# A change to a kernel

A Trainium2 kernel in Tile for eight cores. Each change is traced through the code before it is run; then its result is given, and at the end why.

## The inputs

From the reference program:

~~~python
kernel_name = 'mk_conv_attn_hybrid_d2_conv_nchw128_c48a10'
~~~

The reference program's inputs, by name, type and shape, before any split over the cores:

~~~text
x: bfloat16 [4, 128, 64, 64]
L0_conv_norm_w: bfloat16 [128]
L0_conv_norm_b: bfloat16 [128]
L0_conv_Wq: bfloat16 [128, 128]
L0_conv_bq: bfloat16 [128]
L0_conv_Wk: bfloat16 [128, 128]
L0_conv_bk: bfloat16 [128]
L0_conv_Wv: bfloat16 [128, 128]
L0_conv_bv: bfloat16 [128]
L0_conv_Wo: bfloat16 [128, 128]
L0_conv_bo: bfloat16 [128]
L1_attn_W_kv: bfloat16 [2048, 128]
L1_attn_q_proj: bfloat16 [8, 128]
L1_ffn_router_w: bfloat16 [128, 8]
L1_ffn_router_b: bfloat16 [8]
L1_ffn_expert_w: bfloat16 [8, 128, 128]
L1_ffn_expert_b: bfloat16 [8, 128]
~~~

## The kernel

This version passes the check below.

~~~python
import contextlib
import ml_dtypes
import numpy as np
import concourse.bass as bass
from concourse import mybir
ACT = mybir.ActivationFunctionType
OP = mybir.AluOpType
AX = mybir.AxisListType
BF = mybir.dt.bfloat16
F32 = mybir.dt.float32
U32 = mybir.dt.uint32
I32 = mybir.dt.int32
GROUPS = [list(range(8))]
C = 128
GROUP_UNITS = [[0, 1, 2], [3]]
BIG = 1.0e30
PB = 9
LIMIT = 3500.0
def input_shard_spec():
    return {"x": (("core_a", "core_b"), None, None, None)}
def const_tables():
    ident = np.eye(128, dtype=np.float32)
    gmat = np.kron(np.eye(32, dtype=np.float32), np.full((4, 4), 0.25, np.float32))
    hm = np.zeros((128, 8), np.float32)
    for j in range(4):
        for k in range(8):
            hm[32 * j + k, k] = 1.0
    first = np.ones((128, 128), np.float32)
    first[:, 0:96:12] = 0.0
    first[:, 96:128:4] = 0.0
    iota = np.tile(np.arange(8, dtype=np.float32), (128, 1))
    f = np.concatenate([ident, gmat, iota, first], axis=1)
    up = np.triu(np.ones((128, 128), np.float32))
    sel = np.zeros((128, 8, 128), np.float32)
    for e in range(8):
        sel[e, e, :] = 1.0
    b = np.concatenate([ident, up, 8.0 * up, np.full((128, 128), 8.0, np.float32), sel.reshape(128, 1024), hm], axis=1)
    pm = np.zeros((8, 128, 4, 8), np.float32)
    for p in range(8):
        for r in range(8):
            same = r // 2 == p // 2
            cur = same and p % 2 == 1 and r % 2 == 0
            pm[p, :, 0, r] = 1.0 if same else 0.0
            pm[p, :, 1, r] = 1.0 if cur else 0.0
            pm[p, :, 2, r] = 0.0 if same else -BIG
            pm[p, :, 3, r] = 0.0 if cur else -BIG
    return f, b.astype(ml_dtypes.bfloat16), pm.reshape(8 * 128, 32)
def kernel(tc, ins, outs):
    nc = tc.nc
    out = outs[0].rearrange("b c h w -> c b (h w)")
    x = ins["x"].rearrange("b c h w -> c (b h w)")
    ftab, btab, ptab = const_tables()
    ftab_d = nc.inline_tensor(ftab, name="ftab")
    btab_d = nc.inline_tensor(btab, name="btab")
    ptab_d = nc.inline_tensor(ptab, name="ptab")
    with (
        tc.tile_pool(name="const", bufs=1) as cp,
        tc.tile_pool(name="work", bufs=2) as wp,
        tc.tile_pool(name="psum", bufs=1, space=bass.MemoryType.PSUM) as pp,
    ):
        main = contextlib.ExitStack()
        main.enter_context(tc.block(schedule_with_timeline_sim=True))
        def ps_w(dt=F32):
            return pp.tile([128, 512], dt, name="w", tag="w", bufs=2)
        def ps_s():
            return pp.tile([128, 2, 512], F32, name="s", tag="s", bufs=2)
        def ps_o(k, dt=F32):
            return pp.tile([128, 512], dt, name="o%d" % k, tag="o%d" % k, bufs=1)
        xk = cp.tile([128, 4096], BF, name="xk")
        xq = cp.tile([128, 2048], BF, name="xq")
        for i in range(4):
            nc.sync.dma_start(xk[:, i * 1024:(i + 1) * 1024], x[:, i * 1024:(i + 1) * 1024])
        wq, wk, wv, wo = [cp.tile([128, 128], BF, name=n) for n in ("wq", "wk", "wv", "wo")]
        ft = cp.tile([128, 392], F32, name="ft")
        bt = cp.tile([128, 4 * 128 + 1024 + 8], BF, name="bt")
        nc.scalar.dma_start(bt[:, 0:128], btab_d[:, 0:128])
        for t, n in ((wq, "Wq"), (wk, "Wk"), (wv, "Wv"), (wo, "Wo")):
            nc.scalar.dma_start(t[:], ins["L0_conv_" + n][:, :])
        nc.scalar.dma_start(ft[:], ftab_d[:, :])
        idf, gmat, iota, first = ft[:, 0:128], ft[:, 128:256], ft[:, 256:264], ft[:, 264:392]
        idb, triu, tri8, ones8 = (bt[:, 128 * i:128 * i + 128] for i in range(4))
        sel = bt[:, 512:1536].rearrange("p (e f) -> p e f", e=8)
        hmask = bt[:, 1536:1544]
        vecs_b = cp.tile([128, 8], BF, name="vecs_b")
        cols = ("norm_w", "norm_b", "bq", "bv")
        for i, n in enumerate(cols):
            nc.sync.dma_start(vecs_b[:, i:i + 1], ins["L0_conv_" + n].rearrange("(p o) -> p o", o=1))
        bo_r = cp.tile([1, 128], BF, name="bo_r")
        nc.sync.dma_start(bo_r[:], ins["L0_conv_bo"].rearrange("(o p) -> o p", o=1))
        pid = nc.sync.partition_id()
        nc.sync.dma_start(xq[:, 0:512], x[:, bass.ds((pid % 2) * 1536, 512)])
        nc.sync.dma_start(bt[:, 128:1544], btab_d[:, 128:1544])
        nc.sync.dma_start(xq[:, 512:1536], x[:, bass.ds((pid % 2) * 1536 + 512, 1024)])
        nc.sync.dma_start(xq[:, 1536:2048], x[:, bass.ds((pid % 2) * 512 + 3072, 512)])
        pm = cp.tile([128, 4, 8], F32, name="pm")
        nc.sync.dma_start(pm[:].rearrange("p a b -> p (a b)"), ptab_d[bass.ds(pid * 128, 128), :])
        wkv = wp.tile([128, 8, 2, 128], BF, name="wkv", tag="ks", bufs=3)
        nc.sync.dma_start(wkv[:], ins["L1_attn_W_kv"].rearrange("(h d k) c -> d h k c", h=8, k=2))
        qp = cp.tile([8, 128], BF, name="qp")
        nc.sync.dma_start(qp[:], ins["L1_attn_q_proj"][:, :])
        rw_b = cp.tile([128, 8], BF, name="rw_b")
        nc.sync.dma_start(rw_b[:], ins["L1_ffn_router_w"][:, :])
        rb_b = cp.tile([128, 8], BF, name="rb_b")
        nc.sync.dma_start(rb_b[:], ins["L1_ffn_router_b"].rearrange("(o e) -> o e", o=1).broadcast_to([128, 8]))
        ew = cp.tile([128, 8, 128], BF, name="ew")
        nc.sync.dma_start(ew[:], ins["L1_ffn_expert_w"].rearrange("e d c -> d e c"))
        eb = cp.tile([8, 128], BF, name="eb")
        nc.sync.dma_start(eb[:], ins["L1_ffn_expert_b"][:, :])
        nhalf = cp.tile([128, 4], F32, name="nhalf")
        nc.vector.memset(nhalf[:], -0.5)
        ones1 = cp.tile([1, 128], BF, name="ones1")
        nc.vector.memset(ones1[:], 1.0)
        vecs = cp.tile([128, 8], F32, name="vecs")
        nc.vector.tensor_copy(vecs[:, 0:4], vecs_b[:, 0:4])
        nw, nb_ = vecs[:, 0:1], vecs[:, 1:2]
        zero = cp.tile([128, 640], BF, name="zero")
        nc.gpsimd.memset(zero[:], 0.0)
        def warm_up(n):
            wu = ps_s()
            for i in range(n):
                nc.tensor.matmul(wu[:, i % 2, :], lhsT=zero[:, 0:128], rhs=zero[:, 128:640], start=True, stop=True)
        warm_up(8)
        wT = cp.tile([128, 3, 128], BF, name="wT")
        tp = ps_w(BF)
        for i, w in enumerate((wq, wk, wv)):
            nc.tensor.transpose(tp[:, i * 128:(i + 1) * 128], w[:], idb)
        nc.scalar.copy(wT[:].rearrange("p a b -> p (a b)"), tp[:, 0:384])
        SC = 128.0 ** -0.5
        mp = ps_w()
        nc.tensor.matmul(mp[:, 0:128], lhsT=wT[:, 0, :], rhs=wT[:, 1, :], start=True, stop=True)
        nc.tensor.matmul(mp[:, 128:256], lhsT=wT[:, 2, :], rhs=wo[:], start=True, stop=True)
        msb = cp.tile([128, 128], F32, name="msb")
        wvo = cp.tile([128, 128], F32, name="wvo")
        nc.scalar.copy(msb[:], mp[:, 0:128])
        nc.scalar.copy(wvo[:], mp[:, 128:256])
        st = cp.tile([128, 8, 6], F32, name="st")
        for i in range(8):
            nc.vector.bn_stats(st[:, i, :], xk[:, i * 512:(i + 1) * 512])
        mv = cp.tile([128, 2], F32, name="mv")
        nc.vector.bn_aggr(mv[:], st[:].rearrange("p a b -> p (a b)"))
        m2 = cp.tile([128, 2], F32, name="m2")
        nc.vector.tensor_copy(m2[:, 0:1], mv[:, 0:1])
        nc.vector.scalar_tensor_tensor(out=m2[:, 1:2], in0=mv[:, 0:1], scalar=mv[:, 0:1], in1=mv[:, 1:2], op0=OP.mult, op1=OP.add)
        gps = ps_w()
        nc.tensor.matmul(gps[:, 0:2], lhsT=gmat, rhs=m2[:], start=True, stop=True)
        gs = cp.tile([128, 8], F32, name="gs")
        nc.vector.tensor_copy(gs[:, 0:2], gps[:, 0:2])
        nc.vector.tensor_tensor(out=gs[:, 2:3], in0=gs[:, 0:1], in1=gs[:, 0:1], op=OP.mult)
        nc.vector.scalar_tensor_tensor(out=gs[:, 3:4], in0=gs[:, 1:2], scalar=1e-5, in1=gs[:, 2:3], op0=OP.add, op1=OP.subtract)
        nc.gpsimd.tensor_tensor(out=gs[:, 4:5], in0=gs[:, 3:4], in1=nhalf[:, 0:1], op=OP.pow)
        av = cp.tile([128, 4], F32, name="av")
        nc.vector.tensor_tensor(out=av[:, 0:1], in0=gs[:, 4:5], in1=nw, op=OP.mult)
        nc.vector.tensor_tensor(out=av[:, 1:2], in0=gs[:, 0:1], in1=av[:, 0:1], op=OP.mult)
        nc.vector.tensor_tensor(out=av[:, 2:3], in0=nb_, in1=av[:, 1:2], op=OP.subtract)
        a_c, b_c = av[:, 0:1], av[:, 2:3]
        ga = cp.tile([128, 128], BF, name="ga")
        va = cp.tile([128, 128], BF, name="va")
        nc.vector.tensor_scalar(out=ga[:], in0=msb[:], scalar1=a_c, scalar2=SC, op0=OP.mult, op1=OP.mult)
        nc.vector.tensor_scalar(out=va[:], in0=wvo[:], scalar1=a_c, scalar2=None, op0=OP.mult)
        warm_up(8)
        qps = ps_w()
        nc.tensor.matmul(qps[:, 0:1], lhsT=wT[:, 1, :], rhs=vecs_b[:, 2:3], start=True, stop=False)
        nc.tensor.matmul(qps[:, 0:1], lhsT=msb[:], rhs=b_c, start=False, stop=True)
        qb = cp.tile([128, 1], F32, name="qb")
        nc.vector.tensor_scalar(out=qb[:], in0=qps[:, 0:1], scalar1=a_c, scalar2=SC, op0=OP.mult, op1=OP.mult)
        qt = cp.tile([128, 2048], BF, name="qt")
        def make_q(i):
            p = ps_w()
            nc.tensor.matmul(p[:], lhsT=ga[:], rhs=xq[:, i * 512:(i + 1) * 512], start=True, stop=True)
            nc.vector.tensor_scalar(out=qt[:, i * 512:(i + 1) * 512], in0=p[:], scalar1=a_c, scalar2=qb[:], op0=OP.mult, op1=OP.add)
        va_all = cp.tile([128, 32, 130], BF, name="va_all")
        nc.gpsimd.memset(va_all[:, :, 128:129], 1.0)
        def make_v(g):
            p = ps_w()
            for k in range(4):
                nc.tensor.matmul(p[:, k * 128:(k + 1) * 128], lhsT=xk[:, (4 * g + k) * 128:(4 * g + k + 1) * 128], rhs=va[:], start=True, stop=True)
            copy = nc.scalar.copy if g < 3 else nc.vector.tensor_copy
            copy(va_all[:, 4 * g:4 * g + 4, 0:128], p[:].rearrange("p (a b) -> p a b", a=4))
        onec = cp.tile([128, 1], BF, name="onec")
        nc.vector.memset(onec[:], 1.0)
        onem = cp.tile([128, 128], BF, name="onem")
        nc.vector.memset(onem[:], 1.0)
        kn = cp.tile([128, 1], F32, name="kn")
        unsafe = cp.tile([128, 4], F32, name="unsafe")
        sf0 = cp.tile([128, 1], F32, name="sf0")
        early = [True]
        def ps_g(k):
            return ps_o(k) if early[0] else ps_w()
        def key_norms():
            parts = []
            for i in range(8):
                sq = wp.tile([128, 2, 512], BF, name="sq", tag="p", bufs=PB)
                nc.scalar.activation(sq[:, 0, :], xk[:, i * 512:(i + 1) * 512], ACT.Square)
                parts.append(sq[:, 0, :])
            pk = ps_g(0)
            for i, part in enumerate(parts):
                for c in range(4):
                    q = 4 * i + c
                    nc.tensor.matmul(pk[:, q:q + 1], lhsT=part[:, c * 128:(c + 1) * 128], rhs=onec[:], start=True, stop=True)
            m = cp.tile([128, 1], F32, name="kmax")
            nc.vector.tensor_reduce(out=m[:], in_=pk[:, 0:32], axis=AX.X, op=OP.max)
            mb = cp.tile([128, 128], F32, name="kmaxb")
            nc.vector.tensor_copy(mb[:], m[:].broadcast_to([128, 128]))
            pr = ps_g(1)
            nc.tensor.matmul(pr[:, 0:128], lhsT=mb[:], rhs=idf, start=True, stop=True)
            nc.vector.tensor_reduce(out=kn[:], in_=pr[:, 0:128], axis=AX.X, op=OP.max)
        def guard(u):
            q = qt[:, u * 512:(u + 1) * 512]
            sq = wp.tile([128, 2, 512], BF, name="sq", tag="p", bufs=PB)
            nc.vector.tensor_tensor(out=sq[:, 0, :], in0=q, in1=q, op=OP.mult)
            pk = ps_g(0)
            nc.tensor.matmul(pk[:], lhsT=onem[:], rhs=sq[:, 0, :], start=True, stop=True)
            qn = wp.tile([128, 1], F32, name="qn")
            nc.vector.tensor_reduce(out=qn[:], in_=pk[:], axis=AX.X, op=OP.max)
            sf = sf0 if u == 0 else wp.tile([128, 1], F32, name="sf")
            nc.vector.tensor_scalar(out=sf[:], in0=qn[:], scalar1=kn[:], scalar2=LIMIT, op0=OP.mult, op1=OP.is_le)
            if u:
                nc.vector.tensor_scalar(out=q, in0=q, scalar1=sf[:], scalar2=None, op0=OP.mult)
            nc.vector.tensor_scalar(out=unsafe[:, u:u + 1], in0=sf[:], scalar1=-1.0, scalar2=1.0, op0=OP.mult, op1=OP.add)
        make_q(0)
        key_norms()
        guard(0)
        early[0] = False
        for g in range(3):
            make_v(g)
        crow = cp.tile([128, 128], F32, name="crow")
        def make_crow():
            bb = cp.tile([128, 128], F32, name="bb")
            nc.vector.tensor_copy(bb[:], b_c.broadcast_to([128, 128]))
            bvb = cp.tile([128, 128], BF, name="bvb")
            nc.vector.tensor_copy(bvb[:], vecs_b[:, 3:4].broadcast_to([128, 128]))
            cps = ps_w()
            nc.tensor.matmul(cps[:, 0:128], lhsT=bb[:], rhs=wvo[:], start=True, stop=False)
            nc.tensor.matmul(cps[:, 0:128], lhsT=bvb[:], rhs=wo[:], start=False, stop=False)
            nc.tensor.matmul(cps[:, 0:128], lhsT=ones1[:], rhs=bo_r[:], start=False, stop=True)
            nc.vector.tensor_copy(crow[:], cps[:, 0:128])
        t1 = cp.tile([128, 16, 128], F32, name="t1")
        def make_xt(i):
            p = ps_w(BF)
            for k in range(4):
                nc.tensor.transpose(p[:, k * 128:(k + 1) * 128], xq[:, (4 * i + k) * 128:(4 * i + k + 1) * 128], idb)
            nc.vector.tensor_tensor(
                out=t1[:, 4 * i:4 * i + 4, :], in0=p[:].rearrange("p (a b) -> p a b", a=4),
                in1=crow[:].unsqueeze(1).broadcast_to([128, 4, 128]), op=OP.add,
            )
        wkT = cp.tile([128, 8, 128], BF, name="wkT")
        wvT = cp.tile([128, 8, 128], BF, name="wvT")
        qsel = cp.tile([128, 4, 8, 32], BF, name="qsel")
        rbf = cp.tile([128, 8], F32, name="rbf")
        rwf = cp.tile([128, 8], F32, name="rwf")
        nc.gpsimd.memset(qsel[:], 0.0)
        def setup_rest():
            make_crow()
            yield
            for k in range(1, 4):
                make_q(k)
                yield
                guard(k)
                yield
            for k in range(4):
                make_xt(k)
                yield
            for kv, dst in ((0, wkT), (1, wvT)):
                for g in range(2):
                    p = ps_w(BF)
                    for k in range(4):
                        nc.tensor.transpose(p[:, k * 128:(k + 1) * 128], wkv[:, 4 * g + k, kv, :], idb)
                    nc.vector.tensor_scalar(out=dst[:, 4 * g:4 * g + 4, :].rearrange("p a b -> p (a b)"), in0=p[:], scalar1=0.5, scalar2=None, op0=OP.mult)
                    yield
            p = ps_w(BF)
            nc.tensor.transpose(p[:, 0:8], qp[:], idb[0:8, 0:8])
            for u in range(4):
                for i in range(2):
                    nc.vector.tensor_scalar(
                        out=qsel[:, u].rearrange("p (j i) m -> p j i m", i=2)[:, :, i, 2 * (u % 3) + i],
                        in0=p[:, 0:8].rearrange("p (j i) -> p j i", i=2)[:, :, i], scalar1=1.0, scalar2=None, op0=OP.mult,
                    )
            nc.gpsimd.tensor_copy(rbf[:], rb_b[:])
            nc.gpsimd.tensor_copy(rwf[:], rw_b[:])
        r0s = [cp.tile([128, 4, 4, 32], BF, name="r0_%d" % g) for g in range(2)]
        w0s = [cp.tile([128, 4 * len(us), 4, 32], BF, name="w0_%d" % g) for g, us in enumerate(GROUP_UNITS)]
        ptall = cp.tile([128, 16, 128], BF, name="ptall")
        mv2 = cp.tile([128, 16, 2], F32, name="mv2")
        ve2 = cp.tile([128, 16], F32, name="ve2")
        rs2 = cp.tile([128, 16], F32, name="rs2")
        t2bs = {}
        for t in r0s + w0s + [ptall]:
            nc.gpsimd.memset(t[:], 0.0)
        ssbs = [cp.tile([128, 512], F32, name="ssb%d" % g) for g in range(2)]
        ebase = cp.tile([128, 4], F32, name="ebase")
        nc.vector.memset(ebase[:], float(np.e))
        one1 = cp.tile([1, 1], F32, name="one1")
        nc.vector.memset(one1[:], 1.0)
        kss = {}
        vs = cp.tile([128, 16, 1024], BF, name="vs")
        zT1 = cp.tile([128, 4, 512], BF, name="zT1")
        def ln_stats(t, tag):
            s6 = wp.tile([128, 4, 6], F32, name="s6" + tag)
            mvt = wp.tile([128, 4, 2], F32, name="mv" + tag)
            for c in range(4):
                nc.vector.bn_stats(s6[:, c, :], t[:, c, :])
            for c in range(4):
                nc.vector.bn_aggr(mvt[:, c, :], s6[:, c, :])
            ve = wp.tile([128, 4], F32, name="ve" + tag)
            nc.vector.tensor_scalar(out=ve[:], in0=mvt[:, :, 1], scalar1=1e-5, scalar2=None, op0=OP.add)
            rs = wp.tile([128, 4], F32, name="rs" + tag)
            nc.gpsimd.tensor_tensor(out=rs[:], in0=ve[:], in1=nhalf[:], op=OP.pow)
            return mvt, rs
        def ln_apply(t, z, mvt, rs):
            for c in range(4):
                nc.vector.tensor_scalar(
                    out=z[:, c, :], in0=t[:, c, :], scalar1=mvt[:, c, 0:1], scalar2=rs[:, c:c + 1], op0=OP.subtract, op1=OP.mult,
                )
        def bcast_all(dst, src):
            with tc.collective(replica_groups=GROUPS, shared_outs=[dst], sems=1) as cc:
                (rv,) = cc.sems
                cc.remote_dma_broadcast_einops(dst, src, remote_sem=rv, repeat="R p f -> S p R f")
                cc.wait_inc(rv, 16, acquire=[dst])
        def front(item, p):
            kind, u, idx = item
            if kind == "k":
                nc.tensor.matmul(p, lhsT=wkT[:, idx, :], rhs=zT1[:, u, :], start=True, stop=True)
            else:
                c, g = idx // 2, idx % 2
                nc.tensor.matmul(p, lhsT=zT1[:, u, c * 128:(c + 1) * 128], rhs=wvT[:, 4 * g:4 * g + 4, :].rearrange("p a b -> p (a b)"), start=True, stop=True)
        def back(item, p):
            kind, u, idx = item
            th = wp.tile([128, 512], F32, name="th", tag="th", bufs=2)
            nc.scalar.activation(th[:], p, ACT.Tanh)
            if kind == "k":
                dst = kss[u][:, idx, :]
            else:
                dst = vs[:, 4 * u + idx // 2, (idx % 2) * 512:(idx % 2) * 512 + 512]
            nc.vector.scalar_tensor_tensor(out=dst, in0=th[:], scalar=1.0, in1=p, op0=OP.add, op1=OP.mult)
        oacc = {}
        def post1(u):
            t = t1[:, 4 * u:4 * u + 4]
            for a in range(2):
                o = oacc.pop((u, a))[:].rearrange("p (b f) -> p b f", b=2)
                rinv = wp.tile([128, 2], F32, name="rinv")
                nc.vector.reciprocal(out=rinv[:], in_=o[:, :, 128])
                for b in range(2):
                    c = 2 * a + b
                    nc.vector.scalar_tensor_tensor(
                        out=t[:, c, :], in0=o[:, b, 0:128], scalar=rinv[:, b:b + 1], in1=t[:, c, :], op0=OP.mult, op1=OP.add,
                    )
            yield
            mv1, rs1 = ln_stats(t, "a")
            yield
            yield
            z = wp.tile([128, 4, 128], BF, name="z1")
            ln_apply(t, z, mv1, rs1)
            yield
            pz = ps_w(BF) if u < 3 else ps_o(1, BF)
            for c in range(4):
                nc.tensor.transpose(pz[:, c * 128:(c + 1) * 128], z[:, c, :], idb)
            nc.vector.tensor_copy(zT1[:, u, :], pz[:])
            yield
            kss[u] = wp.tile([128, 8, 512], BF, name="ks", tag="ks", bufs=3)
            if u == 3:
                hold[0] = True
                yield from wide(3, "k")
                hold[0] = False
                scores(3, ps_w())
                yield
                yield from wide(3, "v")
                return
            items = [("k", u, h) for h in range(8)] + [("v", u, q) for q in range(8 if u < 2 else 0)]
            prev = None
            sc = 0
            for it in items + [None]:
                p = None
                if it is not None:
                    p = ps_w()
                    front(it, p[:])
                if prev is not None:
                    back(prev[0], prev[1][:])
                prev = (it, p)
                sc += 1
                if sc == (11 if u < 2 else 9):
                    scores(u, ps_w())
                yield
            if u == 2:
                while not staged[0]:
                    yield
                yield from wide(2, "v")
        hold, staged, vdone = [False], [False], set()
        def wide(u, kind):
            prev = None
            for k in (0, 2, 4, 6, None):
                p = None
                if k is not None:
                    p = ps_s()
                    for d in range(2):
                        front((kind, u, k + d), p[:, d, :])
                if prev is not None:
                    if kind == "k":
                        dst = kss[u][:, prev[0]:prev[0] + 2, :].rearrange("p a b -> p (a b)")
                    else:
                        dst = vs[:, 4 * u + prev[0] // 2, :]
                    nc.scalar.activation(dst, prev[1][:].rearrange("p a b -> p (a b)"), ACT.Silu, scale=2.0)
                prev = (k, p)
                if k is None and kind == "v":
                    vdone.add(u)
                if kind == "v" or k == 6:
                    yield
        def scores(u, sp):
            g = u // 3
            ssb = ssbs[g]
            for ii in range(2):
                for j in range(4):
                    nc.tensor.matmul(
                        sp[32 * j:32 * j + 32, :], lhsT=qsel[:, u, 2 * j + ii, :], rhs=kss[u][:, 2 * j + ii, :],
                        start=ii == 0, stop=ii == 1, tile_position=(0, 32 * j),
                    )
            if u % 3 == 0:
                nc.vector.tensor_copy(ssb[:], sp[:])
            else:
                nc.vector.tensor_tensor(out=ssb[:], in0=sp[:], in1=ssb[:], op=OP.add)
            if u == GROUP_UNITS[g][-1]:
                mloc = wp.tile([128, 1], F32, name="mloc")
                nc.vector.tensor_reduce(out=mloc[:], in_=ssb[:], axis=AX.X, op=OP.max)
                mall = wp.tile([128, 8, 1], F32, name="mall")
                bcast_all(mall[:], mloc[:])
                maxes[g] = (mloc, mall)
        maxes, ready = {}, {}
        flag = cp.tile([1, 1], F32, name="flag")
        flag_i = cp.tile([1, 1], I32, name="flag_i")
        run = {}
        def heads(g):
            units = GROUP_UNITS[g]
            nu = len(units)
            nch = 4 * nu
            w = 8 * nch
            r0, w0, ssb = r0s[g], w0s[g], ssbs[g]
            mloc, mall = maxes[g]
            mm = wp.tile([128, 2, 8], F32, name="mm")
            nc.vector.tensor_tensor(out=mm[:], in0=pm[:, 2:4, :], in1=mall[:].rearrange("p r o -> p o r").broadcast_to([128, 2, 8]), op=OP.add)
            mx = wp.tile([128, 2], F32, name="mx")
            nc.vector.tensor_reduce(out=mx[:], in_=mm[:], axis=AX.X, op=OP.max)
            px = ps_w()
            nc.tensor.transpose(px[0:1, 0:128], mloc[:], idf)
            nc.tensor.transpose(px[0:1, 128:256], mx[:, 0:1], idf)
            nc.tensor.transpose(px[0:1, 256:384], mx[:, 1:2], idf)
            row = wp.tile([1, 384], F32, name="row")
            nc.vector.tensor_copy(row[:], px[0:1, 0:384])
            yield
            mp = wp.tile([1, 4, 16, 2], F32, name="mp")
            nc.vector.memset(mp[:], 0.0)
            own, same, pre = (row[:, 128 * k:128 * k + 128].rearrange("p (j u i) -> p j u i", j=4, i=2) for k in range(3))
            nc.vector.tensor_reduce(out=mp[:, :, 0, :], in_=pre[:, :, 0:nu, :].rearrange("p j u i -> p j i u"), axis=AX.X, op=OP.max)
            if g == 0:
                mtot = cp.tile([1, 4, 2], F32, name="mtot")
                nc.vector.tensor_reduce(out=mtot[:], in_=same[:, :, 0:nu, :].rearrange("p j u i -> p j i u"), axis=AX.X, op=OP.max)
                run["m"] = mtot
            else:
                nc.vector.tensor_tensor(out=mp[:, :, 0, :], in0=mp[:, :, 0, :], in1=run["m"][:], op=OP.max)
            for u in range(1, nu):
                nc.vector.tensor_tensor(out=mp[:, :, u, :], in0=mp[:, :, u - 1, :], in1=own[:, :, u - 1, :], op=OP.max)
            py = ps_w()
            nc.tensor.matmul(py[:, 0:1], lhsT=mp[:].rearrange("p j u i -> p (j u i)"), rhs=one1[:], start=True, stop=True)
            mprev = wp.tile([128, 1], F32, name="mprev")
            nc.vector.tensor_copy(mprev[:], py[:, 0:1])
            yield
            mcum = wp.tile([128, 512], F32, name="mcum", tag="f", bufs=4)
            nc.vector.tensor_tensor_scan(out=mcum[:], data0=ssb[:], data1=ssb[:], initial=mprev[:], op0=OP.max, op1=OP.max)
            df = wp.tile([128, 512], F32, name="df", tag="f", bufs=4)
            nc.vector.tensor_tensor(out=df[:], in0=ssb[:], in1=mcum[:], op=OP.subtract)
            yield
            e = cp.tile([128, 512], BF, name="e%d" % g)
            nc.scalar.activation(e[:], df[:], ACT.Exp)
            yield
            pe = ps_w(BF)
            for c in range(4):
                nc.tensor.transpose(pe[:, c * 128:(c + 1) * 128], e[:, c * 128:(c + 1) * 128], idb)
            eT = cp.tile([128, 8, nu, 4], BF, name="eT%d" % g)
            for u in range(nu):
                nc.vector.tensor_copy(
                    eT[:].rearrange("p (j i) u c -> p u c j i", i=2)[:, u],
                    pe[:].rearrange("p (c j k) -> p c j k", c=4, j=4)[:, :, :, 2 * u:2 * u + 2],
                )
            eTf = eT[:].rearrange("p h u c -> p (h u c)")
            yield
            def prefix(src, row, tag):
                inc = wp.tile([128, 8, nch], F32, name="inc" + tag, tag="inc")
                tot = cp.tile([128, 8, nch], F32, name="tot%s%d" % (tag, g))
                tf = tot[:].rearrange("p h c -> p (h c)")
                flat = inc[:].rearrange("p h c -> p (h c)")
                nc.vector.tensor_copy(tf, src)
                nc.vector.tensor_tensor_scan(out=flat, data0=first[:, 96 * g:96 * g + w], data1=tf, initial=0.0, op0=OP.mult, op1=OP.add)
                msg = wp.tile([128, 9], F32, name="msg", tag="msg")
                nc.vector.tensor_copy(msg[:, 0:8], inc[:, :, nch - 1])
                nc.vector.tensor_reduce(out=msg[:, 8:9], in_=unsafe[:], axis=AX.X, op=OP.add)
                ball = wp.tile([128, 8, 9], F32, name="ball" + tag)
                bcast_all(ball[:], msg[:])
                if g == 1 and tag == "u":
                    nc.vector.tensor_reduce(out=flag[:, 0:1], in_=ball[0:1, :, 8], axis=AX.X, op=OP.add)
                    nc.vector.tensor_copy(flag_i[:], flag[:, 0:1])
                nc.vector.tensor_tensor(out=tf, in0=flat, in1=tf, op=OP.subtract)
                return tot, ball
            def pred(ball, tag):
                o = wp.tile([128, 2, 8], F32, name="pred" + tag)
                for row in ((0, 1) if g == 0 else (1,)):
                    tmp = wp.tile([128, 8, 8], F32, name="wtmp", tag="wtmp")
                    nc.vector.tensor_tensor(out=tmp[:], in0=ball[:, :, 0:8], in1=pm[:, row, :].unsqueeze(2).broadcast_to([128, 8, 8]), op=OP.mult)
                    nc.vector.tensor_reduce(out=o[:, row], in_=tmp[:].rearrange("p r f -> p f r"), axis=AX.X, op=OP.add)
                if g == 0:
                    keep = cp.tile([128, 8], F32, name="keep" + tag)
                    nc.vector.tensor_copy(keep[:], o[:, 0])
                    run[tag] = keep
                else:
                    nc.vector.tensor_tensor(out=o[:, 1], in0=o[:, 1], in1=run[tag][:], op=OP.add)
                return o[:, 1]
            pu = ps_w()
            nc.tensor.matmul(pu[:, 128:128 + w], lhsT=ones8, rhs=eTf, start=True, stop=True)
            nc.tensor.matmul(pu[:, 0:w], lhsT=tri8, rhs=eTf, start=True, stop=True)
            exu, ballu = prefix(pu[:, 128:128 + w], 0, "u")
            uf = wp.tile([128, 8, nch], F32, name="uf", tag="uf")
            nc.vector.tensor_tensor(out=uf[:].rearrange("p h c -> p (h c)"), in0=pu[:, 0:w], in1=exu[:].rearrange("p h c -> p (h c)"), op=OP.add)
            yield
            while g + 2 not in vdone:
                yield
            pW = ps_w()
            for c in range(nch):
                for h in range(8):
                    q = h * nch + c
                    nc.tensor.matmul(pW[:, q:q + 1], lhsT=vs[:, 12 * g + c, h * 128:(h + 1) * 128], rhs=eTf[:, q:q + 1], start=True, stop=True)
            exw, ballw = prefix(pW[:, 0:w], 1, "w")
            yield
            up = pred(ballu, "u")
            nc.vector.tensor_tensor(out=uf[:], in0=uf[:], in1=up.unsqueeze(2).broadcast_to([128, 8, nch]), op=OP.add)
            rf = wp.tile([128, 8, nu, 4], F32, name="rf", tag="rf")
            nc.vector.reciprocal(out=rf[:].rearrange("p h u c -> p (h u c)"), in_=uf[:].rearrange("p h c -> p (h c)"))
            for u in range(nu):
                nc.vector.tensor_scalar(
                    out=r0[:, :, :, 2 * u:2 * u + 2], in0=rf[:].rearrange("p (j i) u c -> p u c j i", i=2)[:, u],
                    scalar1=1.0, scalar2=None, op0=OP.mult,
                )
            yield
            pr = ps_w(BF)
            for c in range(4):
                nc.tensor.transpose(pr[:, c * 128:(c + 1) * 128], r0[:, c].rearrange("p j k -> p (j k)"), idb)
            rsum = cp.tile([128, 512], BF, name="rsum%d" % g)
            nc.vector.tensor_copy(rsum[:], pr[:])
            yield
            wpv = pred(ballw, "w")
            nc.vector.tensor_tensor(out=exw[:], in0=exw[:], in1=wpv.unsqueeze(2).broadcast_to([128, 8, nch]), op=OP.add)
            for u in range(nu):
                nc.vector.tensor_copy(
                    w0[:, 4 * u:4 * u + 4, :, 2 * u:2 * u + 2],
                    exw[:].rearrange("p (j i) (u c) -> p u c j i", i=2, u=nu)[:, u],
                )
            yield
            wT_ = cp.tile([128, nch, 128], BF, name="wT_%d" % g)
            for u in range(nu):
                pw = ps_w(BF)
                for c in range(4):
                    nc.tensor.transpose(pw[:, c * 128:(c + 1) * 128], w0[:, 4 * u + c].rearrange("p j k -> p (j k)"), idb)
                nc.vector.tensor_copy(wT_[:, 4 * u:4 * u + 4, :].rearrange("p a b -> p (a b)"), pw[:])
                yield
            ready[g] = (e, rsum, wT_)
        def warm(dst, n=1):
            for _ in range(n):
                nc.tensor.matmul(dst, lhsT=zero[:, 0:128], rhs=zero[:, 128:128 + dst.shape[-1]], start=False, stop=False, skip_group_check=True)
        def attn(units):
            e, rsum, wT_ = ready[units[0] // 3]
            items = [(u, c, j) for u in units for c in (0, 2) for j in (0, 2)]
            pos, rbds, pend = {}, {}, []
            def masks(u):
                rbd = wp.tile([128, 2, 512], BF, name="rbd")
                for k in range(2):
                    q = 2 * (u % 3) + k
                    nc.vector.tensor_scalar(out=rbd[:, k], in0=rsum[:], scalar1=hmask[:, q:q + 1], scalar2=None, op0=OP.mult)
                rbds[u] = rbd
            def outer(n, u, c, j):
                rbd = rbds[u]
                pa = ps_s()
                for k in range(2):
                    for d in range(2):
                        r = slice(32 * (j + d), 32 * (j + d) + 32)
                        nc.tensor.matmul(
                            pa[:, d, k * 256:(k + 1) * 256].rearrange("p (i t) -> p i t", i=2), lhsT=e[r, (c + k) * 128:(c + k + 1) * 128],
                            rhs=rbd[r, :, (c + k) * 128:(c + k + 1) * 128], start=True, stop=True, tile_position=(32 * (j + d), 0),
                        )
                am = wp.tile([128, 2, 4, 128], BF, name="am", tag="p", bufs=PB)
                amr = wp.tile([128, 2, 2, 256], BF, name="amr", tag="p", bufs=PB)
                nc.scalar.copy(amr[:].rearrange("p d k f -> p (d k f)"), pa[:].rearrange("p a b -> p (a b)"))
                src = amr[:].rearrange("p d k (i t) -> p (d k i) t", i=2)
                nc.vector.tensor_tensor(
                    out=am[:].rearrange("p a b t -> p (a b) t"), in0=src, in1=triu.unsqueeze(1).broadcast_to([128, 8, 128]), op=OP.mult,
                )
                pend.append((u, c, j, am))
            def weigh():
                u, c0, j, am = pend.pop(0)
                if c0 == 0 and j == 0:
                    pos[u] = ps_o(0)
                po = pos[u]
                for k in range(2):
                    c = c0 + k
                    oc = po[:, c * 128:(c + 1) * 128]
                    if j == 0:
                        nc.tensor.matmul(oc, lhsT=rsum[:, c * 128:(c + 1) * 128], rhs=wT_[:, 4 * (u % 3) + c, :], start=c == 0, stop=False, skip_group_check=True)
                    for h in range(4):
                        nc.tensor.matmul(oc, lhsT=am[:, h // 2, 2 * k + h % 2, :], rhs=vs[:, 4 * u + c, (2 * j + h) * 128:(2 * j + h + 1) * 128], start=False, stop=j == 2 and h == 3, skip_group_check=True)
                if c0 == 2 and j == 2:
                    t = t1[:, 4 * u:4 * u + 4]
                    nc.vector.tensor_tensor(out=t, in0=po[:].rearrange("p (c f) -> p c f", c=4), in1=t, op=OP.add)
                    t2b = wp.tile([128, 4, 128], BF, name="t2b", bufs=4)
                    nc.gpsimd.tensor_copy(t2b[:].rearrange("p a b -> p (a b)"), t.rearrange("p a b -> p (a b)"))
                    t2bs[u] = t2b
                    s6 = wp.tile([128, 4, 6], F32, name="s6b")
                    for c in range(4):
                        nc.vector.bn_stats(s6[:, c, :], t[:, c, :])
                    for c in range(4):
                        nc.vector.bn_aggr(mv2[:, 4 * u + c, :], s6[:, c, :])
                    nc.vector.tensor_scalar(out=ve2[:, 4 * u:4 * u + 4], in0=mv2[:, 4 * u:4 * u + 4, 1], scalar1=1e-5, scalar2=None, op0=OP.add)
                    nc.gpsimd.tensor_tensor(out=rs2[:, 4 * u:4 * u + 4], in0=ve2[:, 4 * u:4 * u + 4], in1=nhalf[:], op=OP.pow)
                    active.append(prep(u))
            masks(units[0])
            yield
            for n, it in enumerate(items):
                while hold[0]:
                    yield
                outer(n, *it)
                if it[1:] == (0, 2) and it[0] != units[-1]:
                    masks(it[0] + 1)
                if len(pend) > 2:
                    weigh()
                yield
            while pend:
                weigh()
                yield
        zTs, pTs = {}, {}
        def prep(u):
            yield
            z = wp.tile([128, 4, 128], F32, name="z2", tag="f", bufs=4)
            nb2 = wp.tile([128, 4], F32, name="nb2")
            nc.vector.scalar_tensor_tensor(out=nb2[:], in0=mv2[:, 4 * u:4 * u + 4, 0], scalar=-1.0, in1=rs2[:, 4 * u:4 * u + 4], op0=OP.mult, op1=OP.mult)
            for c in range(4):
                q = 4 * u + c
                if c != 1:
                    nc.scalar.activation(z[:, c, :], t1[:, q, :], ACT.Identity, scale=rs2[:, q:q + 1], bias=nb2[:, c:c + 1])
                else:
                    nc.vector.tensor_scalar(out=z[:, c, :], in0=t1[:, q, :], scalar1=mv2[:, q, 0:1], scalar2=rs2[:, q:q + 1], op0=OP.subtract, op1=OP.mult)
            yield
            pz = ps_w()
            for c in range(4):
                nc.tensor.transpose(pz[:, c * 128:(c + 1) * 128], z[:, c, :], idf)
            zTf = wp.tile([128, 512], F32, name="zTf", tag="f", bufs=4)
            nc.scalar.copy(zTf[:], pz[:])
            zT = wp.tile([128, 512], BF, name="z2T", bufs=4)
            nc.vector.tensor_copy(zT[:], zTf[:])
            zTs[u] = zT
            yield
            pl = ps_w()
            for c in range(4):
                nc.tensor.matmul(pl[:, c * 8:(c + 1) * 8], lhsT=zTf[:, c * 128:(c + 1) * 128], rhs=rwf[:], start=True, stop=True)
            lg = wp.tile([128, 4, 8], F32, name="lg")
            nc.vector.tensor_tensor(out=lg[:], in0=pl[:, 0:32].rearrange("p (c e) -> p c e", c=4), in1=rbf[:].unsqueeze(1).broadcast_to([128, 4, 8]), op=OP.add)
            mx = wp.tile([128, 4, 8], F32, name="mx8")
            ix = wp.tile([128, 4, 8], U32, name="ix8")
            for c in range(4):
                nc.vector.max(out=mx[:, c, :], in_=lg[:, c, :])
            d = wp.tile([128, 4], F32, name="d12")
            nc.vector.tensor_tensor(out=d[:], in0=mx[:, :, 1], in1=mx[:, :, 0], op=OP.subtract)
            ed = wp.tile([128, 4], F32, name="ed")
            nc.gpsimd.tensor_tensor(out=ed[:], in0=ebase[:], in1=d[:], op=OP.pow)
            for c in range(4):
                nc.vector.max_index(out=ix[:, c, :], in_max=mx[:, c, :], in_values=lg[:, c, :])
            ixf = wp.tile([128, 4, 2], F32, name="ixf")
            nc.vector.tensor_copy(ixf[:], ix[:, :, 0:2])
            oh = wp.tile([128, 2, 4, 8], F32, name="oh")
            for k in range(2):
                nc.vector.tensor_tensor(out=oh[:, k], in0=iota.unsqueeze(1).broadcast_to([128, 4, 8]), in1=ixf[:, :, k:k + 1].broadcast_to([128, 4, 8]), op=OP.is_equal)
            yield
            g = wp.tile([128, 4, 2], F32, name="g12")
            sd = wp.tile([128, 4], F32, name="sd")
            nc.vector.tensor_scalar(out=sd[:], in0=ed[:], scalar1=1.0, scalar2=None, op0=OP.add)
            nc.vector.reciprocal(out=g[:, :, 0], in_=sd[:])
            nc.vector.tensor_tensor(out=g[:, :, 1], in0=g[:, :, 0], in1=ed[:], op=OP.mult)
            for k in range(2):
                nc.vector.tensor_tensor(out=oh[:, k], in0=oh[:, k], in1=g[:, :, k:k + 1].broadcast_to([128, 4, 8]), op=OP.mult)
            nc.vector.tensor_tensor(out=ptall[:, 4 * u:4 * u + 4, 0:8], in0=oh[:, 0], in1=oh[:, 1], op=OP.add)
            yield
            pq = ps_w(BF)
            for c in range(4):
                nc.tensor.transpose(pq[:, c * 128:(c + 1) * 128], ptall[:, 4 * u + c, :], idb)
            pT = wp.tile([128, 512], BF, name="pT")
            nc.scalar.copy(pT[:], pq[:])
            pTs[u] = pT
        def experts():
            pend, pfs = [], {}
            def begin(u):
                pf = ps_o(1)
                pfs[u] = pf
                nc.tensor.matmul(pf[:], lhsT=eb[:], rhs=pTs[u][0:8, :], start=True, stop=False)
                for c in range(4):
                    nc.tensor.matmul(pf[:, c * 128:(c + 1) * 128], lhsT=t2bs[u][:, c, :], rhs=idb, start=False, stop=False)
            def gate(n, u, e_):
                pb = ps_s()
                for k in range(2):
                    nc.tensor.matmul(pb[:, k, :], lhsT=sel[:, e_ + k, :], rhs=pTs[u][:], start=True, stop=True)
                xe = wp.tile([128, 2, 512], BF, name="xe", tag="p", bufs=PB)
                src = pb
                if n % 4:
                    src = wp.tile([128, 2, 512], BF, name="gb", tag="p", bufs=PB)
                    nc.scalar.copy(src[:].rearrange("p a b -> p (a b)"), pb[:].rearrange("p a b -> p (a b)"))
                nc.vector.tensor_tensor(out=xe[:], in0=src[:], in1=zTs[u][:].unsqueeze(1).broadcast_to([128, 2, 512]), op=OP.mult)
                pend.append((u, e_, xe))
            def expert():
                u, e_, xe = pend.pop(0)
                if e_ == 0:
                    begin(u)
                pf = pfs[u]
                for k in range(2):
                    nc.tensor.matmul(pf[:], lhsT=ew[:, e_ + k, :], rhs=xe[:, k, :], start=False, stop=e_ + k == 7)
                if e_ == 6:
                    ob = wp.tile([128, 512], BF, name="ob")
                    nc.scalar.copy(ob[:], pf[:])
                    oall = wp.tile([128, 8, 512], BF, name="oall", tag="ks", bufs=3)
                    bcast_all(oall[:], ob[:])
                    for r in range(8):
                        t0 = (r % 2) * 1536 + u * 512 if u < 3 else 3072 + (r % 2) * 512
                        nc.sync.dma_start(out[:, r // 2, t0:t0 + 512], oall[:, r, :])
            n = 0
            for u in range(4):
                while u not in pTs:
                    if pend:
                        expert()
                    yield
                for e_ in range(0, 8, 2):
                    while hold[0]:
                        yield
                    gate(n, u, e_)
                    n += 1
                    if len(pend) > 2:
                        expert()
                    yield
            while pend:
                expert()
                yield
        s_tiles, av_queue, active, fast = {}, [], [], [True]
        def emit_s(t):
            if t < 64:
                u, g = t // 16, t % 16
                s = ps_s()
                for k in range(2):
                    kt = 2 * g + k
                    nc.tensor.matmul(s[:, k, :], lhsT=xk[:, kt * 128:(kt + 1) * 128], rhs=qt[:, u * 512:(u + 1) * 512], start=True, stop=True)
                s_tiles[t] = s
        def emit_exp(t):
            p = wp.tile([128, 2, 512], BF, name="p", tag="p", bufs=PB)
            scale = sf0[:] if fast[0] and t < 16 else 1.0
            nc.scalar.activation(p[:].rearrange("p a b -> p (a b)"), s_tiles.pop(t)[:].rearrange("p a b -> p (a b)"), ACT.Exp, scale=scale)
            av_queue.append((t, p))
        def emit_av():
            t, p = av_queue.pop(0)
            u, g = t // 16, t % 16
            for c in range(4):
                if g == 0 and c % 2 == 0:
                    oacc[(u, c // 2)] = ps_o(c // 2)
                o = oacc[(u, c // 2)]
                for k in range(2):
                    kt = 2 * g + k
                    nc.tensor.matmul(
                        o[:, (c % 2) * 256:(c % 2) * 256 + 129], lhsT=p[:, k, c * 128:(c + 1) * 128], rhs=va_all[:, kt, 0:129],
                        start=kt == 0 and c % 2 == 0, stop=kt == 31, skip_group_check=True,
                    )
            if g == 15:
                active.append(post1(u))
                advance()
        def advance():
            for g in list(active):
                if next(g, "done") == "done":
                    active.remove(g)
        def drain():
            while active:
                advance()
        def group(g):
            while g not in maxes:
                yield
            yield
            yield
            yield from heads(g)
        def stream():
            for g in range(2):
                while g not in ready:
                    yield
                yield from attn(GROUP_UNITS[g])
        emit_s(0)
        active.append(setup_rest())
        active.append(group(0))
        for t in range(64):
            emit_s(t + 1)
            emit_exp(t)
            lag = 6 if t < 8 else 4 if t < 10 else 2
            if 3 <= t + 3 < 8:
                make_v(t + 3)
            while len(av_queue) > (lag if t < 63 else 0):
                emit_av()
            if t >= 8:
                advance()
            if 52 <= t < 63:
                advance()
        staged[0] = True
        active.insert(0, active.pop())
        active.append(group(1))
        prio = set(active)
        att = stream()
        active.append(att)
        active.append(experts())
        while active:
            for g in list(active):
                for _ in range(2 if g in prio or g is att else 1):
                    if g in active and next(g, "done") == "done":
                        active.remove(g)
        main.close()
        def slow_stage1(u):
            make_q(u)
            make_xt(u)
            nm = wp.tile([2, 512], BF, name="nm")
            pn = ps_w()
            for c in range(4):
                m8 = wp.tile([128, 8], F32, name="m8")
                for i in range(8):
                    p = ps_s()
                    nc.tensor.matmul(p[:, 0, :], lhsT=qt[:, u * 512 + c * 128:u * 512 + (c + 1) * 128], rhs=xk[:, i * 512:(i + 1) * 512], start=True, stop=True)
                    nc.vector.tensor_reduce(out=m8[:, i:i + 1], in_=p[:, 0, :], axis=AX.X, op=OP.max)
                hl = wp.tile([128, 3], F32, name="hl")
                nc.vector.tensor_reduce(out=hl[:, 2:3], in_=m8[:], axis=AX.X, op=OP.max)
                nc.vector.tensor_scalar(out=hl[:, 2:3], in0=hl[:, 2:3], scalar1=-1.0, scalar2=None, op0=OP.mult)
                hb = wp.tile([128, 1], BF, name="hb")
                nc.vector.tensor_copy(hb[:], hl[:, 2:3])
                nc.vector.tensor_copy(hl[:, 0:1], hb[:])
                nc.vector.tensor_tensor(out=hl[:, 1:2], in0=hl[:, 2:3], in1=hl[:, 0:1], op=OP.subtract)
                nc.tensor.transpose(pn[0:2, c * 128:(c + 1) * 128], hl[:, 0:2], idf)
            nc.vector.tensor_copy(nm[:], pn[0:2, :])
            for t in range(16 * u, 16 * u + 16):
                s = ps_s()
                for k in range(2):
                    kt = 2 * (t % 16) + k
                    nc.tensor.matmul(s[:, k, :], lhsT=xk[:, kt * 128:(kt + 1) * 128], rhs=qt[:, u * 512:(u + 1) * 512], start=True, stop=False)
                    nc.tensor.matmul(s[:, k, :], lhsT=ones2[:], rhs=nm[:], start=False, stop=True)
                s_tiles[t] = s
                emit_exp(t)
                emit_av()
        ones2 = cp.tile([2, 128], BF, name="ones2")
        nc.vector.memset(ones2[:], 1.0)
        vdone.clear()
        fast[0] = False
        for state in (ready, maxes, pTs, zTs, t2bs, kss, run):
            state.clear()
        redo = nc.values_load(flag_i[0:1, 0:1], min_val=0, max_val=32)
        with tc.If(redo > 0):
            for u in range(4):
                slow_stage1(u)
                drain()
                if u >= 2:
                    for _ in heads(u - 2):
                        pass
            for units in GROUP_UNITS:
                for _ in attn(units):
                    pass
                drain()
            for _ in experts():
                pass
~~~

## The check

Each version is built for the chip and then run in the instruction-level simulator with its race detector on. The run must end, and the outputs must be finite and agree with the reference within bounds. A version can fail by a data race, a semaphore race, a deadlock, NaN or inf, wrong values, a read of memory that it has not written, or a refusal by the build. The simulator fills memory that was never written with NaN and refuses most reads of bytes that still belong to an earlier tile. Tile gives a tile its slot at its first write; tiles of one tag take their slots in the order in which the code first writes them, while other ready work may be reordered; a deadlock over slots is found when the kernel is built.

## Change 1, to the kernel above

~~~diff
--- before.py
+++ after.py
@@ -384,6 +384,7 @@
                 while not staged[0]:
                     yield
                 yield from wide(2, "v")
+        prio = set()
         hold, staged, vdone = [False], [False], set()
         def wide(u, kind):
             prev = None
@@ -615,7 +616,9 @@
                         nc.vector.bn_aggr(mv2[:, 4 * u + c, :], s6[:, c, :])
                     nc.vector.tensor_scalar(out=ve2[:, 4 * u:4 * u + 4], in0=mv2[:, 4 * u:4 * u + 4, 1], scalar1=1e-5, scalar2=None, op0=OP.add)
                     nc.gpsimd.tensor_tensor(out=rs2[:, 4 * u:4 * u + 4], in0=ve2[:, 4 * u:4 * u + 4], in1=nhalf[:], op=OP.pow)
-                    active.append(prep(u))
+                    p = prep(u)
+                    active.insert(0, p)
+                    prio.add(p)
             masks(units[0])
             yield
             for n, it in enumerate(items):
@@ -685,7 +688,7 @@
             pq = ps_w(BF)
             for c in range(4):
                 nc.tensor.transpose(pq[:, c * 128:(c + 1) * 128], ptall[:, 4 * u + c, :], idb)
-            pT = wp.tile([128, 512], BF, name="pT")
+            pT = wp.tile([128, 512], BF, name="pT", bufs=4)
             nc.scalar.copy(pT[:], pq[:])
             pTs[u] = pT
         def experts():
@@ -805,7 +808,7 @@
         staged[0] = True
         active.insert(0, active.pop())
         active.append(group(1))
-        prio = set(active)
+        prio.update(active)
         att = stream()
         active.append(att)
         active.append(experts())
~~~

### Trace

1. Hunks in order.
   - Hunk 1 binds `prio = set()` in `kernel`, beside `hold, staged, vdone`. No memory.
   - Hunk 2, in `weigh`: `p = prep(u)`, `active.insert(0, p)`, `prio.add(p)`. It moves the code order of `z2`, `zTf`, `z2T`, `ed`, `oh`, `pT`, tag `f` (4 slots) and PSUM tag `w` (2 banks).
   - Hunk 3 gives `pT` `bufs=4`, up from the pool's 2.
   - Hunk 4 turns the assignment `prio = set(active)` into `prio.update(active)`.

2. Names. Does `weigh` see `prio`? It is a closure on `kernel`'s local, bound before the first attention step, and `update` mutates that same set. `p` is local to `weigh`, which uses no other `p`. Both resolve.

3. List handling. `attn` runs inside `for g in list(active)`, a copy, so an insert at the front neither skips nor repeats an entry. The new prep starts in the next round, with two steps per round. The loop tests `g in active` before each step, so a finished prep is not advanced again.

4. Pace in the main path. `att` takes two steps a round and a unit has four items, so units finish about two rounds apart. A prep has six segments: round r runs 1 and 2, r+1 runs 3 and 4, r+2 runs 5 and 6. prep(1) runs segments 1 and 2 while prep(0) runs 5 and 6. `ed` and `oh` live from segment 4 to 5, so one of each is live across a round boundary, against two slots.

5. Tag `f`. `z` lives from segment 2 to 3 and `zTf` from 3 to 4. `heads(1)` makes `mcum` and `df` in one step and keeps `df` into the next. With one prep between rounds that is at most about three live of four. Every wait has its release earlier in the code.

6. Tag `w`. In `prep`, `pz`, `pl` and `pq` are each written and fully read within one segment. The same holds for `px`, `py`, `pe`, `pu`, `pW`, `pr` and `pw` in `heads`. Moving whole segments leaves no bank held by a later reader.

7. Can a faster prep outrun the experts on `pT`? Four units need four tiles; `bufs=4`, and `z2T` and `t2b` also have 4. No prep waits on an expert's release.

8. `experts` may start earlier. `pf = ps_o(1)` shares tag `o1` with `pz` of `post1(3)`. `post1(3)` ran two segments by t=63; round 1 makes `z1`, round 2 makes `pz`. Unit 0's `weigh` ends at n=5, about the seventh `att` step, so round 4 or later; `begin(0)` follows a prep after that. The order `pz`, then `pf`, holds. `oall` in tag `ks` likewise comes after `kss[3]`, made in round 2.

9. `hold[0]` gates `outer` and `gate`, which use tag `s`; `prep` uses no `s` tile, so it may run through the hold. Tag `p`: two `am` kept, two `xe` kept, plus two transient, six of nine.

10. Slow path. `attn([0, 1, 2])` now leaves preps in order 2, 1, 0, and `drain()` steps them in lockstep. Three `ed` and three `oh` then want two slots. Does that lock? The third, unit 0's, waits for unit 2's release; unit 2's segment 5 reads only `ed`, `oh` and fresh `g12` and `sd`, none of which waits on unit 0. Ready work may overtake, so the slot frees. In tag `f`, three `z` and the first `zTf` fill four slots; the next `zTf` waits for unit 2's transposes, which are ready. `pq` of unit 2 follows `pl` of unit 0 in tag `w`, and `pl(0)` needs only `zTf(0)` and a bank freed by `lg`; no cycle.

11. Order 2, 1, 0 against `experts` reading 0 first: all `pT` fit in four slots, and `pTs` is keyed by `u`. `ptall`, `mv2` and `rs2` are indexed by `4 * u`, so values do not change.

12. Space. `pT` grows by 2 × 1024 B per partition. Summed with 32 B padding: the const pool is about 115,696 B (largest `vs` 32,768, `va_all` 8,320, `xk` 8,192, `t1` 8,192). The work pool is about 89,280 B (`ks` 24,576, `p` 18,432, `f` 8,192, `pT` now 4,096). The total is 204,976 B. The Trainium skill's SBUF page gives about 208 KiB usable, 212,992 B, leaving some 8,000 B.

13. Collectives. The emission order of `bcast_all` for experts and `heads(1)` may shift, but the one program gives every core the same order. No semaphore is added. `prep`'s instructions, operands and engines are untouched, and Tile orders their accesses.

14. Weighing. No certain fault appears. The riskiest spot is the reversed prep order in the slow path, together with early `pT` writes; `bufs=4` on `pT` closes the second and independent segment-5 readers close the first. The forecast is a pass, with a slot deadlock as the remaining risk.

Verdict before the run: it passes the check (chance of passing: 86 in 100).

### Result

The version passed the check.

## Why change 1 passed

A near version deadlocked:

~~~text
concourse.bass_interp.DeadlockException: Deadlock detected!
Tile pT_5701 (needed by I-5702, InstTensorCopy from kernel.py::692) is waiting for a slot of tag 'pT' (without tag= or offset=, a tile's tag is its name) of pool 'work' (bufs=2); all of that tag's slots are held by pT_5687, pT_5694.
If the tiles on a line above must be live at the same time, raise bufs= for their tag or give some of them another tag.
Core 0, ins I-5849, InstTensorCopy from kernel.py::692 deadlocked waiting for instruction I-5702, InstTensorCopy from kernel.py::692 to start in instruction I-5849
[cut]
~~~

From that version to this one:

~~~diff
--- before.py
+++ after.py
@@ -689,5 +689,5 @@
             for c in range(4):
                 nc.tensor.transpose(pq[:, c * 128:(c + 1) * 128], ptall[:, 4 * u + c, :], idb)
-            pT = wp.tile([128, 512], BF, name="pT")
+            pT = wp.tile([128, 512], BF, name="pT", bufs=4)
             nc.scalar.copy(pT[:], pq[:])
             pTs[u] = pT
~~~

The easiest place to break is the slow path under `with tc.If(redo > 0):`. There `attn([0, 1, 2])` runs to its end before `drain()`. Because `weigh` does `active.insert(0, p)`, the list stands as preps 2, 1, 0, and `advance()` steps them in lockstep, so `pT` is first written in that order. `experts()` starts later and takes units 0, 1, 2, 3.

With two slots, the tiles of units 2 and 1 hold both, and unit 0 needs the third. Their readers, `gate` and `begin` for units 1 and 2, cannot go first: the `pb`, `xe` and `pf` tiles stand behind unit 0's in their tags, and unit 0's need `pTs[0]`.

The near version's message shows the wait for a slot. `pT_5701` waits while `pT_5687` and `pT_5694` hold both slots of `bufs=2`. The ids are seven apart, which fits lockstep preps; that they are units 2, 1 and 0 of the slow path is likely, since the message does not name units.

`bufs=4` gives each unit of a path its own slot, so none of its four writes waits for that path's experts. In the starting kernel `active.append(prep(u))` kept the order 0, 1, 2, so two slots sufficed. The rule comes from the settled slot order plus the message.

On a chip. No chip run of this version is shown, and a pass in the simulator leaves that open.

The trace in hindsight. Steps 10, 11 and 14 decided it: they found the order 2, 1, 0 against experts reading unit 0 first, and named `bufs=4` as the line that closes it. The cause is right. Step 14 splits the credit wrongly, though: it lets independent segment-5 readers close the reversed prep order, but the near version has the same readers and deadlocked, so `bufs=4` is what closes that order against the experts.

Step 7 overstates: "No prep waits on an expert's release". That holds within one path only. The slow path makes four more `pT` and `z2T` tiles on the same four slots each, so they reuse slots that the main path's experts read; those reads stand earlier in the code.

Step 10's closing of `ed` and `oh` rested on Tile letting ready work overtake, and the pass settles it. Step 12's total, near 205,000 B, recounts within its "about", and the build found space.

To carry over. When a change reorders the generators that produce tiles of one tag, compare the new order of first writes with the order in which consumers release them, on the fallback path too; if they are reversed, count a slot for every tile that must wait.
